# A change to a kernel

A Trainium2 kernel in Tile for eight cores. Each change is traced through the code before it is run; then its result is given, and at the end why.

## The inputs

From the reference program:

~~~python
kernel_name = 'mk_flamingo_gated_d1_seqx_r4_ab5aec'
~~~

The reference program's inputs, by name, type and shape, before any split over the cores:

~~~text
x: bfloat16 [4, 512, 512]
ctx_2048: bfloat16 [4, 1024, 512]
g_xattn: bfloat16 [1]
g_ffn: bfloat16 [1]
L0_xattn_wq: bfloat16 [512, 512]
L0_xattn_bq: bfloat16 [512]
L0_xattn_wkv: bfloat16 [1024, 512]
L0_xattn_bkv: bfloat16 [1024]
L0_xattn_wp: bfloat16 [512, 512]
L0_xattn_bp: bfloat16 [512]
L0_ffn_gate_w: bfloat16 [512, 1536]
L0_ffn_up_w: bfloat16 [512, 1536]
L0_ffn_down_w: bfloat16 [1536, 512]
L0_ffn_gate_scale: bfloat16 [1536]
L0_ffn_up_scale: bfloat16 [1536]
L0_ffn_down_scale: bfloat16 [512]
~~~

## The kernel

This version passes the check below.

~~~python
from contextlib import ExitStack
import concourse.bass as bass
from concourse import mybir
from concourse.libnrt import PhysicalAddress, get_dma_mask_from_physical
from concourse.masks import make_identity
from concourse.replica_groups import logical_to_physical_core_id
FP = mybir.dt.float32
BF = mybir.dt.bfloat16
U16 = mybir.dt.uint16
I32 = mybir.dt.int32
ACT = mybir.ActivationFunctionType
ALU = mybir.AluOpType
AX = mybir.AxisListType
PSUM = bass.MemoryType.PSUM
SUM_LO, SUM_HI = 1e-20, 1e25
MAGIC = 12582912.0
SCALE = 1.0 / (32.0 ** 0.5)
ALL8 = ("core_a", "core_b", "hbm")
BATCH = ("core_a", "core_b")
def input_shard_spec():
    return {
        "x": (BATCH, "hbm", None),
        "ctx_2048": (BATCH, "hbm", None),
        "L0_xattn_wq": ("hbm", None),
        "L0_xattn_bq": ("hbm",),
        "L0_xattn_wp": (ALL8, None),
        "L0_ffn_gate_w": (BATCH, "hbm"),
        "L0_ffn_up_w": (BATCH, "hbm"),
        "L0_ffn_down_w": (None, ALL8),
        "L0_ffn_gate_scale": ("hbm",),
        "L0_ffn_up_scale": ("hbm",),
        "L0_ffn_down_scale": (ALL8,),
    }
def _phys(arm, r):
    return logical_to_physical_core_id(arm.logical - arm.logical % 8 + r, arm.node_id_4)
def _target(arm, r):
    ph = _phys(arm, r)
    pa = PhysicalAddress.from_phys(ph, node_id=arm.node_id_4)
    return dict(
        pid=pa.pnc,
        routing_id=pa.rid,
        dma_engine_mask=get_dma_mask_from_physical(arm.pa.phys, ph),
    )
def _count(arm, src, dst):
    return bin(get_dma_mask_from_physical(_phys(arm, src), _phys(arm, dst))).count("1")
def kernel(tc, ins, outs):
    nc = tc.nc
    out = outs[0]
    V, S, G, T = nc.vector, nc.scalar, nc.gpsimd, nc.tensor
    POOL = mybir.EngineType.Pool
    with ExitStack() as st:
        sb = st.enter_context(tc.tile_pool(name="sb", bufs=1))
        wk = st.enter_context(tc.tile_pool(name="wk", bufs=2))
        pp = st.enter_context(tc.tile_pool(name="pp", bufs=4))
        ps = st.enter_context(tc.tile_pool(name="ps", bufs=1, space=PSUM))
        def s_tile():
            return ps.tile([128, 2, 512], FP, tag="s", bufs=2, name="s")
        def b_tile(dt=FP):
            return ps.tile([128, 512] if dt == FP else [128, 1024], dt, tag="b", bufs=3, name="b")
        ctx_sb = sb.tile([128, 4, 512], BF, name="ctx_sb")
        cv = ins["ctx_2048"].rearrange("a (t p) c -> p (a t) c", p=128)
        x_sb = sb.tile([128, 2, 512], BF, name="x_sb")
        xv = ins["x"].rearrange("a (t p) c -> p (a t) c", p=128)
        wq_sb = sb.tile([128, 2, 512], BF, name="wq_sb")
        wkv_sb = sb.tile([128, 4, 512], BF, name="wkv_sb", tag="wkv_sb")
        S.dma_start(out=ctx_sb[:, 0:2], in_=cv[:, 0:2])
        nc.sync.dma_start(out=x_sb[:, 0], in_=xv[:, 0])
        wqv = ins["L0_xattn_wq"].rearrange("(t p) c -> p t c", p=128)
        nc.sync.dma_start(out=wq_sb[:, 0], in_=wqv[:, 0])
        S.dma_start(out=ctx_sb[:, 2:4], in_=cv[:, 2:4])
        spid = nc.sync.partition_id()
        h256 = (spid % 2) * 256
        wkv = ins["L0_xattn_wkv"]
        bkv = ins["L0_xattn_bkv"]
        bk_sb = sb.tile([128, 2], BF, name="bk_sb")
        bq_sb = sb.tile([128, 2], BF, name="bq_sb")
        bv_b = sb.tile([128, 256], BF, name="bv_b")
        bp_b = sb.tile([128, 512], BF, name="bp_b")
        g_b = sb.tile([128, 2], BF, name="g_b")
        wp_sb = sb.tile([64, 512], BF, name="wp_sb")
        gud = sb.tile([128, 2304], BF, name="gud")
        sc_b = sb.tile([128, 1600], BF, name="sc_b")
        nc.sync.dma_start(out=wkv_sb[:, 0:2], in_=wkv[bass.ds(h256, 256), :].rearrange("(t p) c -> p t c", p=128))
        nc.sync.dma_start(out=bk_sb[:], in_=bkv[bass.ds(h256, 256)].rearrange("(t p) -> p t", p=128))
        nc.sync.dma_start(out=bq_sb[:], in_=ins["L0_xattn_bq"].rearrange("(t p) -> p t", p=128))
        nc.sync.dma_start(out=wq_sb[:, 1], in_=wqv[:, 1])
        nc.sync.dma_start(out=wkv_sb[:, 2:4], in_=wkv[bass.ds(h256 + 512, 256), :].rearrange("(t p) c -> p t c", p=128))
        nc.sync.dma_start(out=x_sb[:, 1], in_=xv[:, 1])
        nc.sync.dma_start(out=gud[:, 0:768], in_=ins["L0_ffn_gate_w"][:, :])
        nc.sync.dma_start(out=gud[:, 768:1536], in_=ins["L0_ffn_up_w"][:, :])
        nc.sync.dma_start(out=sc_b[:, 0:768], in_=ins["L0_ffn_gate_scale"][:].partition_broadcast(128))
        nc.sync.dma_start(out=sc_b[:, 768:1536], in_=ins["L0_ffn_up_scale"][:].partition_broadcast(128))
        nc.sync.dma_start(out=wp_sb[:], in_=ins["L0_xattn_wp"][:, :])
        nc.sync.dma_start(out=gud[:, 1536:2304].rearrange("p (c o) -> p c o", c=12),
                          in_=ins["L0_ffn_down_w"].rearrange("(c p) o -> p c o", p=128))
        nc.sync.dma_start(out=sc_b[:, 1536:1600], in_=ins["L0_ffn_down_scale"][:].partition_broadcast(128))
        nc.sync.dma_start(out=g_b[:, 1:2], in_=ins["g_ffn"][:].partition_broadcast(128))
        nc.sync.dma_start(out=g_b[:, 0:1], in_=ins["g_xattn"][:].partition_broadcast(128))
        nc.sync.dma_start(out=bv_b[:], in_=bkv[bass.ds(h256 + 512, 256)].partition_broadcast(128))
        nc.sync.dma_start(out=bp_b[:], in_=ins["L0_xattn_bp"][:].partition_broadcast(128))
        ms = tc.manual_schedule(engines={mybir.EngineType.PE, mybir.EngineType.Activation, mybir.EngineType.DVE, mybir.EngineType.Pool})
        ms.__enter__()
        junk = sb.tile([128, 512], BF, name="junk")
        V.memset(junk[:], 1.0)
        warm = sb.tile([128, 1], FP, name="warm")
        V.memset(warm[:], 0.0)
        S.activation(warm[:], warm[:], ACT.Tanh)
        ident = sb.tile([128, 128], BF, name="ident")
        make_identity(nc, ident[:])
        ones = sb.tile([128, 1], BF, name="ones")
        V.memset(ones[:], 1.0)
        magic = sb.tile([128, 1], FP, name="magic")
        V.memset(magic[:], MAGIC)
        onef = sb.tile([128, 1], FP, name="onef")
        V.memset(onef[:], 1.0)
        mhalf = sb.tile([128, 1], FP, name="mhalf")
        V.memset(mhalf[:], -0.5)
        tg = sb.tile([128, 2], FP, name="tg")
        bkf = sb.tile([128, 2], FP, name="bkf")
        bqf = sb.tile([128, 2], FP, name="bqf")
        ctxS = sb.tile([128, 4, 512], BF, name="ctxS")
        ctxR = sb.tile([128, 4, 512], BF, name="ctxR")
        xT = [sb.tile([128, 4, 128], BF, name=f"xT{t}") for t in range(2)]
        xR = [sb.tile([128, 4, 128], BF, name=f"xR{t}") for t in range(2)]
        payp = sb.tile([128, 4, 64], BF, name="payp")
        payg = sb.tile([128, 1536], BF, name="payg")
        payd = sb.tile([128, 12, 64], BF, name="payd")
        allp = sb.tile([128, 8, 256], BF, name="allp")
        allg = sb.tile([128, 8, 1536], BF, name="allg")
        alld = sb.tile([128, 8, 768], BF, name="alld")
        oS = [sb.tile([128, 256], BF, name=f"oS{t}") for t in range(2)]
        og = [sb.tile([128, 512], BF, name=f"og{t}") for t in range(2)]
        oR = [o[:, 256:512] for o in og]
        fin = [sb.tile([128, 512], BF, name=f"fin{t}") for t in range(2)]
        land0 = sb.tile([128, 8, 512], BF, name="land0")
        land1 = [sb.tile([128, 8, 256], BF, name=f"land1{t}") for t in range(2)]
        oS2 = [sb.tile([128, 256], BF, name=f"oS2{t}") for t in range(2)]
        og2 = [sb.tile([128, 512], BF, name=f"og2{t}") for t in range(2)]
        oR2 = [o[:, 256:512] for o in og2]
        fin2 = [sb.tile([128, 512], BF, name=f"fin2{t}") for t in range(2)]
        land2 = [sb.tile([128, 8, 512], BF, name=f"land2{t}") for t in range(2)]
        bad1 = sb.tile([1, 16], FP, name="bad1")
        bad8 = sb.tile([1, 8, 16], FP, name="bad8")
        cc = st.enter_context(tc.collective(
            replica_groups=[list(range(8))],
            shared_outs=[ctxR[:], xR[0][:], xR[1][:], allp[:], allg[:], alld[:], oR[0], oR[1],
                         land0[:], land1[0][:], land1[1][:],
                         bad8[:], oR2[0], oR2[1], land2[0][:], land2[1][:]],
            sems=16,
        ))
        s_c, s_x0, s_x1, s_wp, s_wg, s_wd, s_o0, s_o1, s_f0, s_f1, s_f2, s_bad, s_p0, s_p1, s_g0, s_g1 = cc.sems
        def pair_send(dst, src, sem):
            for arm in tc.SwitchCoreId([POOL]):
                me = arm.logical % 8
                cc.remote_dma(dst, src, remote_sem=sem, **_target(arm, me ^ 1))
                cc.wait_inc(sem, _count(arm, me ^ 1, me), acquire=[dst])
        def transpose4(dst, src_blocks, copier):
            n = src_blocks[0].shape[0]
            p = b_tile(BF)
            for k in range(4):
                T.transpose(p[:, k * n:(k + 1) * n], src_blocks[k], ident[:n, :n])
            copier(dst, p[:, 0:4 * n].rearrange("p (k n) -> p k n", k=4))
        def vcopy(o, i):
            V.tensor_copy(o, i)
        def acopy(o, i):
            S.activation(o, i, ACT.Copy)
        def ctx_tile(t):
            transpose4(ctxS[:, :, t * 128:(t + 1) * 128], [ctx_sb[:, t, k * 128:(k + 1) * 128] for k in range(4)], acopy)
        def ln_stats(src, tag):
            stt = wk.tile([128, 6], FP, name=f"st{tag}", tag="bnst")
            V.bn_stats(stt[:], src)
            return ln_rstd(stt[:], tag)
        def ln_rstd(stt, tag):
            mv = sb.tile([128, 2], FP, name=f"mv{tag}")
            V.bn_aggr(mv[:], stt)
            ve = sb.tile([128, 1], FP, name=f"ve{tag}")
            V.tensor_scalar(ve[:], mv[:, 1:2], 1e-5, None, op0=ALU.add)
            rstd = sb.tile([128, 1], FP, name=f"rstd{tag}")
            G.tensor_tensor(rstd[:], ve[:], mhalf[:], op=ALU.pow)
            return mv[:, 0:1], rstd
        def quant(dst, src, scl, sx, first=None, rest=None):
            rest = rest or V
            n, w = src.shape[0], src.shape[1]
            a = wk.tile([128, 512], FP, name="qa", tag="qa")
            if first is S:
                S.activation(a[:n, :w], src, ACT.Identity, bias=magic[:n], scale=scl)
            else:
                V.tensor_scalar(a[:n, :w], src, scl, MAGIC, op0=ALU.mult, op1=ALU.add)
            b = wk.tile([128, 512], FP, name="qb", tag="qb")
            rest.tensor_scalar(b[:n, :w], a[:n, :w], MAGIC + 127.0, MAGIC - 127.0, op0=ALU.min, op1=ALU.max)
            if sx is None:
                rest.tensor_scalar(dst, b[:n, :w], MAGIC, None, op0=ALU.subtract)
            else:
                rest.tensor_scalar(dst, b[:n, :w], MAGIC, sx, op0=ALU.subtract, op1=ALU.mult)
        xst = {}
        def x_stats(t):
            mean, rstd = ln_stats(x_sb[:, t], f"x{t}")
            xc = wk.tile([128, 512], FP, name="xc", tag="xc")
            V.tensor_scalar(xc[:], x_sb[:, t], mean, None, op0=ALU.subtract)
            am = sb.tile([128, 1], FP, name=f"am{t}")
            V.tensor_reduce(am[:], xc[:], axis=AX.X, op=ALU.max, apply_absolute_value=True)
            xst[t] = rstd, xc, am
        def x_quant(t):
            rstd, xc, am = xst[t]
            sx = sb.tile([128, 1], FP, name=f"sx{t}")
            V.tensor_scalar(sx[:], am[:], rstd[:], 1.0 / 127.0, op0=ALU.mult, op1=ALU.mult)
            V.tensor_scalar(sx[:], sx[:], 1e-8, None, op0=ALU.max)
            iv = sb.tile([128, 1], FP, name=f"iv{t}")
            V.reciprocal(iv[:], sx[:])
            V.tensor_scalar(iv[:], iv[:], rstd[:], None, op0=ALU.mult)
            xd = wk.tile([128, 512], BF, name="xd", tag="xd")
            quant(xd[:], xc[:], iv[:], sx[:])
            xst[t] = xd
        def x_out(t):
            transpose4(xT[t][:], [xst[t][:, k * 128:(k + 1) * 128] for k in range(4)], vcopy)
            pair_send(xR[t][:], xT[t][:], (s_x0, s_x1)[t])
        wqT = sb.tile([128, 4, 256], BF, name="wqT")
        wqs, wqi, wqd = [], [], []
        def wq_stats(j):
            am = sb.tile([128, 1], FP, name=f"wam{j}")
            V.tensor_reduce(am[:], wq_sb[:, j], axis=AX.X, op=ALU.max, apply_absolute_value=True)
            sw = sb.tile([128, 1], FP, name=f"wqs{j}")
            V.tensor_scalar(sw[:], am[:], 1.0 / 127.0, 1e-8, op0=ALU.mult, op1=ALU.max)
            iv = sb.tile([128, 1], FP, name=f"wiv{j}")
            V.reciprocal(iv[:], sw[:])
            wqs.append(sw)
            wqi.append(iv)
        def wq_quant(j, rest):
            wd = sb.tile([128, 512], BF, name=f"wd{j}")
            quant(wd[:], wq_sb[:, j], wqi[j][:], None, S if j == 0 else V, rest)
            wqd.append(wd)
        def wq_out(j):
            transpose4(wqT[:, :, j * 128:(j + 1) * 128], [wqd[j][:, k * 128:(k + 1) * 128] for k in range(4)], vcopy)
        wkvT = sb.tile([128, 4, 512], BF, name="wkvT")
        def wkv_tile(t, copier):
            transpose4(wkvT[:, :, t * 128:(t + 1) * 128], [wkv_sb[:, t, k * 128:(k + 1) * 128] for k in range(4)], copier)
        kT = [sb.tile([128, 1024], BF, name=f"kT{j}") for j in range(2)]
        qT = [sb.tile([128, 4, 128], BF, name=f"qT{j}") for j in range(2)]
        vS = sb.tile([128, 8, 8, 33], BF, name="vS")
        G.memset(vS[:, :, :, 32:33], 1.0)
        def ctx_rhs(half, k):
            return (ctxS, ctxR)[half][:, k, :]
        def k_proj(j, half, act):
            p = b_tile()
            for k in range(4):
                T.matmul(p[:], wkvT[:, k, j * 128:(j + 1) * 128], ctx_rhs(half, k), start=(k == 0), stop=(k == 3))
            o = kT[j][:, half * 512:(half + 1) * 512]
            if act:
                S.activation(o, p[:], ACT.Identity, bias=bkf[:, j:j + 1])
            else:
                V.tensor_scalar(o, p[:], bkf[:, j:j + 1], None, op0=ALU.add)
        def q_proj(j, slot):
            src = (xT[0], xR[0], xR[1], xT[1])[slot]
            p = b_tile()
            for k in range(4):
                T.matmul(p[:, 0:128], wqT[:, k, j * 128:(j + 1) * 128], src[:, k, :], start=(k == 0), stop=(k == 3))
            V.tensor_scalar(qT[j][:, slot, :], p[:, 0:128], wqs[j][:], bqf[:, j:j + 1], op0=ALU.mult, op1=ALU.add)
        def v_proj(kp, act):
            p = b_tile()
            for i in range(2):
                half, kk = kp // 2, (kp % 2) * 2 + i
                for k in range(4):
                    T.matmul(p[:, i * 256:(i + 1) * 256], ctx_rhs(half, k)[:, kk * 128:(kk + 1) * 128], wkvT[:, k, 256:512],
                             start=(k == 0), stop=(k == 3))
            o = vS[:, 2 * kp:2 * kp + 2, :, 0:32]
            i = p[:].rearrange("p (c h d) -> p c h d", c=2, h=8)
            if act:
                S.activation(o, i, ACT.Copy)
            else:
                V.tensor_copy(o, i)
        eb = sb.tile([128, 2304], U16, name="eb")
        em = eb[:].bitcast(BF)
        def prep_exp(lo, hi):
            V.tensor_scalar(eb[:, lo:hi], gud[:, lo:hi].bitcast(U16), 0x7F80, None, op0=ALU.bitwise_and)
            V.tensor_scalar(em[:, lo:hi], em[:, lo:hi], 2.0 ** -6, 1.5 * 2.0 ** 20, op0=ALU.max, op1=ALU.mult)
        def round_e4m3(E, lo, hi):
            t1 = wk.tile([128, 768], FP, name="t1", tag="t1")
            E.tensor_tensor(t1[:], gud[:, lo:hi], em[:, lo:hi], op=ALU.add)
            t2 = wk.tile([128, 768], FP, name="t2", tag="t2")
            E.tensor_tensor(t2[:], t1[:], em[:, lo:hi], op=ALU.subtract)
            return t2
        def bcast(dst, src, sem):
            inc = cc.remote_dma_broadcast_einops(dst[:], src, remote_sem=sem, repeat="R p f -> S p R f")
            cc.wait_inc(sem, inc, acquire=[dst[:]])
        def prep_half(E, lo):
            t2 = round_e4m3(E, lo, lo + 768)
            E.tensor_tensor(payg[:, lo:lo + 768], t2[:], sc_b[:, lo:lo + 768], op=ALU.mult)
        def prep_down():
            t2 = round_e4m3(G, 1536, 2304)
            ds2 = sb.tile([128, 64], FP, name="ds2")
            V.tensor_scalar(ds2[:], sc_b[:, 1536:1600], tg[:, 1:2], 0.5, op0=ALU.mult, op1=ALU.mult)
            G.tensor_tensor(payd[:], t2[:].rearrange("p (k i) -> p k i", k=12),
                            ds2[:].unsqueeze(1).broadcast_to([128, 12, 64]), op=ALU.mult)
        def wp_quant():
            am = sb.tile([64, 1], FP, name="wpam")
            V.tensor_reduce(am[:], wp_sb[:], axis=AX.X, op=ALU.max, apply_absolute_value=True)
            sw = sb.tile([64, 1], FP, name="wps")
            V.tensor_scalar(sw[:], am[:], 1.0 / 127.0, 1e-8, op0=ALU.mult, op1=ALU.max)
            iv = sb.tile([64, 1], FP, name="wpiv")
            V.reciprocal(iv[:], sw[:])
            wd = sb.tile([64, 512], BF, name="wpd", tag="wd0")
            quant(wd[:], wp_sb[:], iv[:], sw[:])
            xst["wp"] = wd
        def wp_out():
            transpose4(payp[:], [xst["wp"][:, k * 128:(k + 1) * 128] for k in range(4)], vcopy)
            bcast(allp, payp[:].rearrange("p k n -> p (k n)"), s_wp)
        def gate_w(k, c, base):
            o = base + (c % 6) * 128
            return allg[:, 2 * k + c // 6, o:o + 128]
        def down_w(c, r0, r1):
            return alld[:, r0:r1, c * 64:(c + 1) * 64]
        tiles = [(sl, hp, half) for sl in range(4) for half in range(2) for hp in range(4)]
        s_of, p_of, o_of = {}, {}, {}
        def qk(n):
            sl, hp, half = tiles[n]
            j, r0 = hp // 2, (hp % 2) * 64
            s = s_tile()
            for kk in range(4):
                for hh in range(2):
                    r = r0 + 32 * hh
                    T.matmul(s[:, hh, kk * 128:(kk + 1) * 128],
                             kT[j][r:r + 32, half * 512 + kk * 128: half * 512 + (kk + 1) * 128],
                             qT[j][r:r + 32, sl, :], start=True, stop=True, tile_position=(r, 0))
            s_of[n] = s
        def ex(n):
            p = pp.tile([128, 2, 512], BF, name="p", tag="p")
            S.activation(p[:], s_of.pop(n)[:], ACT.Exp, scale=SCALE)
            p_of[n] = p
        def o_tile():
            return ps.tile([128, 512], FP, tag="o", bufs=1, name="o")
        def o_view(t):
            return t[:, 0:264].rearrange("p (h d) -> p h d", h=8)
        def dummy(t, cols, start=False):
            w = 512 if start else 128
            for _ in range(cols // w):
                T.matmul(t[:, 512 - w:512], junk[:, 0:128], junk[:, 0:w], start=start, stop=True, skip_group_check=True)
        def scale_rows(dst, op, rc):
            t = wk.tile([128, 256], FP, name="on", tag="on")
            V.tensor_tensor(t[:].rearrange("p (h d) -> p h d", h=8), op[:, :, 0:32],
                            rc.unsqueeze(2).broadcast_to([128, 8, 32]), op=ALU.mult)
            V.tensor_tensor(dst, t[:], bv_b[:], op=ALU.add)
        def pv(n):
            sl, hp, half = tiles[n]
            if n % 8 == 0:
                o_of[sl] = o_tile()
            op, p = o_view(o_of[sl]), p_of.pop(n)
            for hh in range(2):
                for kk in range(4):
                    hd = hp * 2 + hh
                    T.matmul(op[:, hd, :], p[:, hh, kk * 128:(kk + 1) * 128], vS[:, half * 4 + kk, hd, :],
                             start=(n % 8 == 0 and hh == 0 and kk == 0), stop=(half == 1 and kk == 3), skip_group_check=True)
        sums = sb.tile([128, 4, 8], FP, name="sums")
        def bad_rows():
            ok = sb.tile([128, 32], FP, name="ok")
            fl = sums[:].rearrange("p s h -> p (s h)")
            V.tensor_scalar(ok[:], fl, SUM_LO, None, op0=ALU.is_ge)
            V.scalar_tensor_tensor(ok[:], fl, SUM_HI, ok[:], op0=ALU.is_le, op1=ALU.mult)
            okm = sb.tile([128, 1], FP, name="okm")
            V.tensor_reduce(okm[:], ok[:], axis=AX.X, op=ALU.min)
            bad = sb.tile([128, 1], BF, name="bad")
            V.tensor_scalar(bad[:], okm[:], -1.0, 1.0, op0=ALU.mult, op1=ALU.add)
            V.memset(bad1[:], 0.0)
            return bad
        def bad_send(bad):
            pc = o_tile()
            T.matmul(pc[0:1, 0:1], bad[:], ones[:], start=True, stop=True)
            V.tensor_copy(bad1[:, 0:1], pc[0:1, 0:1])
            inc = cc.remote_dma_broadcast_einops(bad8[:], bad1[:], remote_sem=s_bad, repeat="R p f -> S p R f")
            cc.wait_inc(s_bad, inc, acquire=[bad8[:]])
        def bad_sum():
            nbad = sb.tile([1, 1], I32, name="nbad")
            tot = sb.tile([1, 1], FP, name="tot")
            V.tensor_reduce(tot[:], bad8[:], axis=AX.XY, op=ALU.add)
            V.tensor_copy(nbad[:], tot[:])
            return nbad
        ocs = {}
        def norm_copy(sl):
            oc = ocs[sl] = wk.tile([128, 8, 33], FP, name="oc", tag="oc")
            V.tensor_copy(oc[:], o_view(o_of[sl]))
        def norm(sl, dst):
            oc = ocs[sl]
            rc = wk.tile([128, 8], FP, name="rc", tag="rc")
            V.reciprocal(rc[:], oc[:, :, 32])
            scale_rows(dst, oc, rc[:])
            V.tensor_copy(sums[:, sl, :], oc[:, :, 32])
        def norm_last(sl, dst):
            op = o_view(o_of[sl])
            rc = wk.tile([128, 8], FP, name="rc", tag="rc")
            V.reciprocal(rc[:], op[:, :, 32])
            scale_rows(dst, op, rc[:])
            S.activation(sums[:, sl, :], op[:, :, 32], ACT.Copy)
        wr = {}
        mode = {"late": False, "tail": False, "hold": False}
        def wp_rel():
            wpr = wr[0] = sb.tile([128, 4, 512], BF, name="wpr", tag="wkv_sb")
            hh = (wr["pid"] % 2) * 128
            src = allp
            for i in range(2):
                for e in range(2):
                    off = (hh + e * 64) if i == 0 else (128 - hh + e * 64)
                    G.tensor_copy(wpr[:, 2 * i + e, :].rearrange("p (r o) -> p r o", r=8), src[:, :, bass.ds(off, 64)])
        def block(t, og, dst, v=""):
            am2 = sb.tile([128, 2], FP, name=f"oam2{v or t}")
            for i in ((0, 1) if t == 0 else (1, 0)):
                V.tensor_reduce(am2[:, i:i + 1], og[:, i * 256:(i + 1) * 256], axis=AX.X, op=ALU.max, apply_absolute_value=True)
                yield 0
            so = sb.tile([128, 1], FP, name=f"so{v or t}")
            V.tensor_tensor(so[:], am2[:, 0:1], am2[:, 1:2], op=ALU.max)
            V.tensor_scalar(so[:], so[:], 1.0 / 127.0, 1e-8, op0=ALU.mult, op1=ALU.max)
            iv = sb.tile([128, 1], FP, name=f"oiv{v or t}")
            V.reciprocal(iv[:], so[:])
            yield 0
            oq = wk.tile([128, 512], BF, name="oq", tag="xd")
            quant(oq[:], og[:], iv[:], None)
            V.tensor_scalar(so[:], so[:], tg[:, 0:1], None, op0=ALU.mult)
            yield 0
            yield 0
            oT = sb.tile([128, 4, 128], BF, name=f"oT{v or t}", tag=f"oT{0 if v else t}")
            transpose4(oT[:], [oq[:, k * 128:(k + 1) * 128] for k in range(4)], vcopy)
            yield 512
            yield 0
            nh = 2 if t else 1
            cw = [slice(h * 512 // nh, (h + 1) * 512 // nh) for h in range(nh)]
            x1 = sb.tile([128, 512], FP, name=f"x1{v or t}", tag=f"x1{0 if v else t}")
            stt = wk.tile([128, 2, 6], FP, name=f"stx{v or t}", tag="bnst2")
            pr = [b_tile() for _ in cw]
            for h, cols in enumerate(cw):
                for k in range(4):
                    T.matmul(pr[h][:, cols], oT[:, k, :], wr[0][:, k, cols], start=(k == 0), stop=(k == 3))
            for h, cols in enumerate(cw):
                V.scalar_tensor_tensor(x1[:, cols], pr[h][:, cols], so[:], xb[t][:, cols], op0=ALU.mult, op1=ALU.add)
            yield 2048
            for h, cols in enumerate(cw):
                V.bn_stats(stt[:, h, :], x1[:, cols])
            mean, rstd = ln_rstd(stt[:, 0:nh, :], f"f{v or t}")
            yield 0
            xn = wk.tile([128, 512], BF, name="xn", tag="xd")
            V.tensor_scalar(xn[:], x1[:], mean, rstd[:], op0=ALU.subtract, op1=ALU.mult)
            yield 0
            xnT = sb.tile([128, 4, 128], BF, name=f"xnT{v or t}", tag=f"xnT{0 if v else t}")
            transpose4(xnT[:], [xn[:, k * 128:(k + 1) * 128] for k in range(4)], vcopy)
            yield 512
            yield 0
            fu = sb.tile([128, 12, 128], BF, name=f"fu{v or t}", tag=f"fu{0 if v else t}")
            for g in range(3):
                at = 3 if t == 0 and g == 0 else 1
                if mode["late"]:
                    s = ps.tile([128, 512], FP, tag="s", bufs=2, name="sg")
                    pw = (s[:], b_tile()[:])
                else:
                    pw = (b_tile()[:], b_tile()[:])
                for w, base in ((0, 0), (1, 768)):
                    for c4 in range(4):
                        for k in range(4):
                            T.matmul(pw[w][:, c4 * 128:(c4 + 1) * 128], gate_w(k, g * 4 + c4, base), xnT[:, k, :],
                                     start=(k == 0), stop=(k == 3))
                        if c4 == at and w == 1 and mode["late"] and t == 0:
                            th = pp.tile([128, 512], FP, name="th", tag="p")
                            S.activation(th[:], pw[0], ACT.Tanh, scale=0.5)
                            gs = pp.tile([128, 512], FP, name="gs", tag="p")
                            S.activation(gs[:], pw[0], ACT.Copy)
                            tt = wk.tile([128, 512], FP, name="tt", tag="t2")
                            S.activation(th[:], th[:], ACT.Identity, bias=onef[:])
                            G.tensor_tensor(tt[:], th[:], gs[:], op=ALU.mult)
                        elif c4 == at and w == 1:
                            th = wk.tile([128, 512], FP, name="th", tag="qa")
                            S.activation(th[:], pw[0], ACT.Tanh, scale=0.5)
                            tt = wk.tile([128, 512], FP, name="tt", tag="qb")
                            V.scalar_tensor_tensor(tt[:], th[:], 1.0, pw[0], op0=ALU.add, op1=ALU.mult)
                        if c4 == 3 and w == 1 and mode["late"] and t == 0:
                            us = wk.tile([128, 512], FP, name="us", tag="t1")
                            S.activation(us[:], pw[1], ACT.Copy)
                            G.tensor_tensor(fu[:, g * 4:(g + 1) * 4, :].rearrange("p c n -> p (c n)"), us[:], tt[:], op=ALU.mult)
                        elif c4 == 3 and w == 1:
                            V.tensor_tensor(fu[:, g * 4:(g + 1) * 4, :].rearrange("p c n -> p (c n)"), pw[1], tt[:], op=ALU.mult)
                        yield 512
            yield -1
            ph = [b_tile() for _ in range(nh)]
            for c0, c1 in (((0, 8), (8, 12)) if t else ((0, 12),)):
                for h in range(nh):
                    cols = slice(h * 512 // nh, (h + 1) * 512 // nh)
                    for c in range(c0, c1):
                        T.matmul(ph[h][:, cols], fu[:, c, :], down_w(c, h * 8 // nh, (h + 1) * 8 // nh), start=(c == 0), stop=(c == 11))
                        if c < 11:
                            yield 512 // nh
                    if c1 == 12:
                        V.tensor_tensor(dst[:, cols], ph[h][:, cols], x1[:, cols], op=ALU.add)
                        yield 1
        def final_send(land, src, sem):
            for arm in tc.SwitchCoreId([POOL]):
                me = arm.logical % 8
                cc.remote_dma(land[:, me, :], src, remote_sem=sem, **_target(arm, 0))
                if me == 0:
                    cc.wait_inc(sem, sum(_count(arm, r, 0) for r in range(8)), acquire=[land[:]])
        def store(land, t, cols):
            with tc.If(spid == 0):
                nc.sync.dma_start(out=out.rearrange("b n c -> (b n) c").rearrange("(r q p) c -> q p r c", r=8, q=2)[t][:, :, cols],
                                  in_=land[:])
        own0, own1 = og[0][:, 0:256], og[1][:, 0:256]
        xb = []
        def run(gens, budget):
            done = 0
            while gens and done < budget and not (mode["tail"] and mode["hold"]):
                c = next(gens[0], None)
                if c is None:
                    gens.pop(0)
                elif c == 0:
                    break
                elif c < 0:
                    mode["hold"] = mode["tail"]
                else:
                    done += c
            return done
        wt = o_tile()
        dummy(wt, 3072, True)
        ctx_tile(0)
        ctx_tile(1)
        x_stats(0)
        wq_stats(0)
        dummy(wt, 512, True)
        ctx_tile(2)
        ctx_tile(3)
        pair_send(ctxR[:], ctxS[:], s_c)
        x_quant(0)
        V.tensor_copy(bkf[:], bk_sb[:])
        V.tensor_copy(bqf[:], bq_sb[:])
        dummy(wt, 1024, True)
        wkv_tile(0, acopy)
        wq_quant(0, V)
        k_proj(0, 0, True)
        wkv_tile(1, acopy)
        x_out(0)
        wq_out(0)
        wkv_tile(2, acopy)
        wkv_tile(3, acopy)
        k_proj(1, 0, True)
        wq_stats(1)
        wq_quant(1, V)
        dummy(wt, 1024, True)
        q_proj(0, 0)
        wq_out(1)
        qk(0)
        qk(1)
        prep_exp(0, 768)
        prep_half(G, 0)
        def late_consts():
            for t in range(2):
                b = sb.tile([128, 512], FP, name=f"xb{t}")
                V.scalar_tensor_tensor(b[:], bp_b[:], tg[:, 0:1], x_sb[:, t], op0=ALU.mult, op1=ALU.add)
                xb.append(b)
        def first(n):
            if n == 0:
                v_proj(0, False)
                prep_exp(768, 1536)
                x_stats(1)
                prep_half(G, 768)
            elif n == 1:
                k_proj(1, 1, True)
                v_proj(1, False)
                x_quant(1)
            elif n == 2:
                S.activation(tg[:], g_b[:], ACT.Tanh)
                v_proj(2, False)
            elif n == 3:
                v_proj(3, False)
                x_out(1)
                bcast(allg, payg[:], s_wg)
            elif n == 4:
                q_proj(0, 1)
                q_proj(1, 1)
                prep_exp(1536, 2304)
                return 1024
            elif n == 5:
                wp_quant()
                prep_down()
            elif n == 8:
                wp_out()
                wr["pid"] = G.partition_id()
                bcast(alld, payd[:].rearrange("p k i -> p (k i)"), s_wd)
                late_consts()
                return 256
            elif n in (11, 12):
                for j in range(2):
                    q_proj(j, n - 9)
                return 1024
            return 0 if n > 4 else 2048
        gens = []
        blk1 = block(1, og[1], fin[1])
        for n in range(34):
            if n < 32:
                ex(n)
            if n == 0:
                k_proj(0, 1, True)
                q_proj(1, 0)
            if n + 2 < 32:
                qk(n + 2)
            m = n - 2
            done = first(n)
            if m >= 0:
                pv(m)
                if m == 16:
                    gens.append(block(0, og[0], fin[0]))
                if m == 23:
                    norm_copy(2)
                if m == 29:
                    mode["late"] = True
                if m not in (29, 30):
                    done += run(gens, 1024 - done)
                if m in (29, 30):
                    pass
                elif m == 23:
                    dummy(b_tile(), 1024 - done, True)
                else:
                    dummy(o_of[tiles[m][0]], (1024 if m % 8 == 7 or m in (24, 25) else 768 if m > 25 else 512) - done)
                if m in (7, 15):
                    norm_copy(m // 8)
                if m == 7:
                    norm(0, own0)
                if m == 15:
                    norm(1, oS[0][:])
                    pair_send(oR[0], oS[0][:], s_o0)
                    wp_rel()
                if m == 25:
                    norm(2, oS[1][:])
                    pair_send(oR[1], oS[1][:], s_o1)
                if m == 29:
                    next(blk1)
        norm_last(3, own1)
        mode["tail"] = True
        wt = o_tile()
        run(gens, 2560)
        budgets = [2560, 1536, 1024, 0, 1024, 2560, 2560, 1024]
        sent, bad = 0, None
        while True:
            c = next(blk1, None)
            if c is None:
                break
            if c == 0 and budgets:
                if len(budgets) == 3:
                    mode["hold"] = False
                want = budgets.pop(0)
                got = run(gens, want)
                if got < want and len(budgets) < 4:
                    dummy(wt, min(1024, want - got), True)
            if not gens and not sent:
                sent = 1
                final_send(land0, fin[0][:], s_f0)
            if len(budgets) == 3 and bad is None:
                bad = bad_rows()
            if len(budgets) == 2 and bad is not True:
                bad_send(bad)
                bad = True
                wt = o_tile()
            if c == 1:
                if sent == 1:
                    final_send(land1[0], fin[1][:, 0:256], s_f1)
                else:
                    final_send(land1[1], fin[1][:, 256:512], s_f2)
                sent += 1
        nbad = bad_sum()
        store(land0, 0, slice(0, 512))
        store(land1[0], 1, slice(0, 256))
        store(land1[1], 1, slice(256, 512))
        ms.__exit__(None, None, None)
        def exact(sl, dst):
            op = o_view(o_tile())
            for hd in range(8):
                j, r = hd // 4, (hd % 4) * 32
                s = s_tile()
                for half in range(2):
                    T.matmul(s[:, half, :], qT[j][r:r + 32, sl, :], kT[j][r:r + 32, half * 512:(half + 1) * 512],
                             start=True, stop=True, tile_position=(r, 0))
                mx = wk.tile([128, 1], FP, name="mx", tag="mx")
                V.tensor_reduce(mx[:], s[:], axis=AX.XY, op=ALU.max)
                V.tensor_scalar(mx[:], mx[:], -SCALE, None, op0=ALU.mult)
                p = pp.tile([128, 2, 512], BF, name="p", tag="p")
                S.activation(p[:], s[:], ACT.Exp, bias=mx[:], scale=SCALE)
                tp = b_tile(BF)
                for kc in range(8):
                    T.transpose(tp[:, kc * 128:(kc + 1) * 128], p[:, kc // 4, (kc % 4) * 128:(kc % 4 + 1) * 128], ident[:])
                pT = pp.tile([128, 8, 128], BF, name="pT", tag="p")
                V.tensor_copy(pT[:].rearrange("p k q -> p (k q)"), tp[:])
                for kc in range(8):
                    T.matmul(op[:, hd, :], pT[:, kc, :], vS[:, kc, hd, :], start=(kc == 0 and hd == 0), stop=(kc == 7),
                             skip_group_check=True)
            rc = wk.tile([128, 8], FP, name="rc", tag="rc")
            V.reciprocal(rc[:], op[:, :, 32])
            scale_rows(dst, op, rc[:])
        flag = nc.values_load(nbad[0:1, 0:1], min_val=0, max_val=1024)
        with tc.If(flag > 0):
            exact(1, oS2[0][:])
            pair_send(oR2[0], oS2[0][:], s_p0)
            exact(2, oS2[1][:])
            pair_send(oR2[1], oS2[1][:], s_p1)
            exact(0, og2[0][:, 0:256])
            exact(3, og2[1][:, 0:256])
            for t, sem in ((0, s_g0), (1, s_g1)):
                for _ in block(t, og2[t], fin2[t], "x"):
                    pass
                final_send(land2[t], fin2[t][:], sem)
                store(land2[t], t, slice(0, 512))
~~~

## The check

Each version is built for the chip and then run in the instruction-level simulator with its race detector on. The run must end, and the outputs must be finite and agree with the reference within bounds. A version can fail by a data race, a semaphore race, a deadlock, NaN or inf, wrong values, a read of memory that it has not written, or a refusal by the build. The simulator fills memory that was never written with NaN and refuses most reads of bytes that still belong to an earlier tile. Tile gives a tile its slot at its first write; tiles of one tag take their slots in the order in which the code first writes them, while other ready work may be reordered; a deadlock over slots is found when the kernel is built. The race detector takes semaphore waits and drains, with what follows from them, as order. Queue order serves between TensorE's matmuls and transposes, except in the row-tile case below; on another engine it does not order a compute instruction's write after an earlier compute instruction's read, whatever the distance. It also counts as data races, when nothing orders them, two engines on one PSUM bank and 32-partition quadrant, reads included; two matmuls from different row tiles of one tiling mode into one bank and quadrant; and two Pool instructions in which different Q7 cores both read or both write the same 16 partitions, the cores being counted from each operand's start partition. A wait on an engine's compute instruction covers its earlier compute instructions. Most reads of SBUF or PSUM bytes last written under another tensor's name are refused, padding included.

## Change 1, to the kernel above

~~~diff
--- before.py
+++ after.py
@@ -457,9 +457,13 @@
                         if c4 == at and w == 1 and mode["late"] and t == 0:
                             th = pp.tile([128, 512], FP, name="th", tag="p")
                             S.activation(th[:], pw[0], ACT.Tanh, scale=0.5)
+                            tt = wk.tile([128, 512], FP, name="tt", tag="t2")
+                            if g == 2:
+                                V.scalar_tensor_tensor(tt[:], th[:], 1.0, pw[0], op0=ALU.add, op1=ALU.mult)
+                                yield 512
+                                continue
                             gs = pp.tile([128, 512], FP, name="gs", tag="p")
                             S.activation(gs[:], pw[0], ACT.Copy)
-                            tt = wk.tile([128, 512], FP, name="tt", tag="t2")
                             S.activation(th[:], th[:], ACT.Identity, bias=onef[:])
                             G.tensor_tensor(tt[:], th[:], gs[:], op=ALU.mult)
                         elif c4 == at and w == 1:
@@ -629,7 +633,7 @@
         mode["tail"] = True
         wt = o_tile()
         run(gens, 2560)
-        budgets = [2560, 1536, 1024, 0, 1024, 2560, 2560, 1024]
+        budgets = [2560, 1024, 512, 0, 1536, 2560, 2560, 1024]
         sent, bad = 0, None
         while True:
             c = next(blk1, None)
~~~

### Trace

1. Hunk one, in `block`, branch `late and t == 0`: `tt` (tag "t2") is named before `gs`. For g == 2, DVE forms `tt` from `th` (tag "p") and PSUM `pw[0]` (tag "s"), then `yield 512` and `continue`; `gs` and the Pool multiply are skipped. Hunk two: `budgets` entries 1, 2 and 4 go from 1536, 1024, 1024 to 1024, 512, 1536.

2. Is the new DVE instruction legal? `V.scalar_tensor_tensor(tt[:], th[:], 1.0, pw[0], ...)` has one SBUF and one PSUM tensor input; the Trainium skill's PSUM page allows at most one tensor input from PSUM on VectorE. Output and inputs are fp32 [128,512]. `th` is written by the preceding Tanh, so DVE waits for ScalarE, and the two readers of that bank are ordered. Legal.

3. Does `continue` skip work? With g == 2, `at` is 1, so it fires at c4 = 1, w = 1. The c4 == 3 test would be false there, and the bottom `yield 512` is replaced by the same value. At c4 = 3, `us` and the Pool product with `tt` still run. No chunk is lost.

4. Tag rotation: "t2" has two slots and still receives one `tt` per late g; "p" has four slots and receives one tile fewer. Each old tile's readers are issued before the slot comes round. Closed.

5. Where is block 0 when the tail begins? It enters at m = 16; its zero yields break `run`. m = 16 to 20: reduce, reduce, reciprocal, quant, extra. m = 21: 512 then 0. m = 22: 2048. m = 23, 24: 0, 0. m = 25: 512 then 0. m = 26, 27, 28: two gate chunks each. m = 29, 30 do not run. m = 31: two more. That makes 8 of 24 chunks (3 g x 2 w x 4 c4), so 16 remain.

6. `run(gens, 2560)` does 5: total 13. The loop pops at each zero of `blk1`, whose first zero went at m = 29. The remaining zeros are the second reduce, reciprocal, quant, extra, after the oT transpose, after `ln_rstd`, after `xn`, and after the xnT transpose: eight, matching eight budgets.

7. Old values: 2560 gives 18, 1536 gives 21, 1024 gives 23, 0 nothing, fifth 1024 gives chunk 24, and then, with done = 512 < 1024, the next step yields -1. `mode["hold"] = mode["tail"]` becomes True. At the sixth pop `len(budgets) == 3` clears hold, and the down projection uses 5 + 5 steps, then 512, 1 and the generator's end in the last 1024. `gens` empties.

8. New values: 2560 gives 18, 1024 gives 20, 512 gives 21, 0 nothing, fifth 1536 gives 24 with done exactly 1536. `done < budget` is false, so `run` returns before reaching `yield -1`. Does the sixth pop still release the block? It first sets `mode["hold"] = False`, then `run` calls `next`, gets -1, and hold becomes True. `run` returns 0 and a dummy is issued.

9. Is hold cleared again? The only clearing line is `if len(budgets) == 3`, and the length is now 2, then 1. The seventh and eighth runs return 0 at once. Block 0 therefore never writes `fin[0]`, and `gens` stays non-empty to the end.

10. Consequences: `if not gens and not sent` never holds, so `final_send(land0, ...)` with its `wait_inc(..., acquire=[land[:]])` is never issued. At blk1's first `c == 1`, only `dst[:, 0:256]` exists, yet `sent` is 0, so the else branch sends `fin[1][:, 256:512]`, which nothing has written at that point. `sent` becomes 1, and the second yield sends `fin[1][:, 0:256]` into `land1[0]`. So `land1[1]` receives unwritten bytes.

11. Later, `store(land0, 0, slice(0, 512))` reads `land0`, which no instruction or remote send ever filled. Half of the output comes from it. The waits for s_f1 and s_f2 are each paired with a send, so no hang arises from them.

12. The DVE edit is sound; the budget edit strands block 0 on every schedule, since the chunk counts are fixed at trace time. First met is the send of the never-written half of `fin[1]`, and then the store of never-written `land0`. NaN in the output is the same fault seen later. The forecast is a read of unwritten memory.

Verdict before the run: it reads memory that it has not written, or goes out of bounds (chance of passing: 3 in 100).

### Result

The version read memory that it had not written, or went out of bounds.

~~~text
concourse.bass_interp.WorkerFailure: Worker process crashed during simulation: 1 (exit code 1)
Worker 1 raised RuntimeError: Attempt to read data for sbuf tensor land0_182 (id: 45) accessed memory that's uninitialized
~~~

## Trying a fix

Steps 8 and 9 found the fault, and step 11 names its symptom. In `land0_182`, `land0` is the destination of the send that is never issued; 182 and id 45 identify the tensor, while the 1s name the worker and its exit. The fifth budget must consume the -1.

~~~diff
--- before.py
+++ after.py
@@ -634,5 +634,5 @@
         wt = o_tile()
         run(gens, 2560)
-        budgets = [2560, 1024, 512, 0, 1536, 2560, 2560, 1024]
+        budgets = [2560, 1024, 512, 0, 2048, 2560, 2560, 1024]
         sent, bad = 0, None
         while True:
~~~

The fifth run takes chunks 22 to 24, stands at 1536 < 2048 and consumes the -1; the sixth pop clears the hold. Down projection then takes 5, 5 and a last 512, 1 and end, so `land0` is sent before both halves of `land1`. The 512-column dummy matches the old one. The remaining risk is the DVE step, now behind the oT copy, with one "b" tile held across it, as before the change. Chance of passing: 90 in 100.

The patched version passed the check.

The pass confirms that the -1 is met before the release and that block 0 finishes; it was not run on a chip. The patch cures the fault: it brings back the send of `land0` with the announced count for which the store waits. The early budgets and the DVE step stay; the fifth run is again topped up with a 512-column dummy. The line `if len(budgets) == 3` stays fragile: it releases once, and a fifth budget that ends on or before the last chunk would strand block 0 again.

## Why change 1 failed

The deciding rule is that a DMA such as the one in `store` may not read SBUF memory before it is written; it comes from the check and the message, while the count comes from the code. `store(land0, ...)` had neither a writer nor an announced count to wait for. In the earlier passing kernel the fifth budget, 1024, had 512 left, so -1 was met before the release. By the code a chip would be harmed too (not run): half the output would come from unwritten `land0`.

The trace in hindsight. The forecast was right. Steps 8 and 9 decided it, and their counts recompute. Step 12 is false in "First met is the send of the never-written half of `fin[1]`, and then the store of never-written `land0`": the message names `land0`. The likely reason is that its store, on the sync queue behind loads only, has no count to wait for, while that send stands late on Pool. Step 10's swapped `fin[1]` sends are a real second fault in the code, not shown by the run. The patched version lacks it, since `gens` empties at the eighth budget and sets `sent` to 1 first. The DVE edit stays in the patched version, so steps 2 to 4 hold.

To carry over. When budgets that drive a generator with a hold marker are changed, check on which side of each release the marker is met: a budget that ends on or before the last chunk defers it to a later run, here after the only line that clears the hold.
